# A change to a kernel

A Trainium2 kernel in raw Bass. Each change is traced through the code before it is run; then its result is given, and at the end why.

## The inputs

The reference program's inputs, by name, type and shape:

~~~text
L0_attn_x: float32 [16, 256, 128]
L0_attn_W_qkv: float32 [384, 128]
L0_attn_W_out: float32 [128, 128]
L0_ffn_centroids: float32 [16, 128]
L0_ffn_expert_biases: float32 [16]
L0_ffn_Wr: float32 [16, 128, 128]
L0_ffn_br: float32 [16, 128]
L0_ffn_Ws: float32 [2, 128, 128]
L0_ffn_bs: float32 [2, 128]
L1_attn_ln_gamma: float32 [128]
L1_attn_ln_beta: float32 [128]
L1_attn_w_qkv: float32 [128, 3072]
L1_attn_w_out: float32 [1024, 128]
L1_ffn_w1_w: float32 [512, 128]
L1_ffn_w1_s: float32 [512]
L1_ffn_w2_w: float32 [512, 128]
L1_ffn_w2_s: float32 [512]
L1_ffn_h1_w: float32 [512, 512]
L1_ffn_h1_s: float32 [512]
L1_ffn_h2_w: float32 [512, 512]
L1_ffn_h2_s: float32 [512]
L1_ffn_w3_w: float32 [128, 512]
L1_ffn_w3_s: float32 [128]
~~~

## The kernel

This version passes the check below. Parts that the changes do not touch are left out, as marked.

~~~python
import concourse.bass as bass
from concourse import mybir
from contextlib import ExitStack
def block_kernel(nc, x, w, const, out):
    F32 = mybir.dt.float32
    F32R = mybir.dt.float32r
    U32 = mybir.dt.uint32
    ALU = mybir.AluOpType
    ACT = mybir.ActivationFunctionType
    AX = mybir.AxisListType
    P = 128
    SEQS, LEN, E = x.shape
    T = LEN // P
    EPS = 1e-5
    LA_GROUPS, LA_PER_GROUP, LA_D = 4, 4, 8
# ... lines 16 to 18 left out
    HEADS, D = 16, 64
    PAIRS = HEADS // 2
    INNER = HEADS * D
    BLK = 512
    BLOCKS = 3 * INNER // BLK
    HALF = D // 2
    QUAD = P // HALF
    QUADS = HEADS // QUAD
    HID_T = 512 // P
    LAYERS = 4
    CHUNKS = 4
    CHUNK = SEQS * T // CHUNKS
    LA, MOE, SA, FFN = range(LAYERS)
    ctx = ExitStack()
    with ctx:
        def sb(name, shape, dt=F32):
            return ctx.enter_context(nc.sbuf_tensor(name, shape, dt))
        def sem(name):
            return ctx.enter_context(nc.semaphore(name))
# ... lines 38 to 45 left out
        yn = sb("yn", [P, T, E])
        xa = sb("xa", [P, T, E])
        xn = sb("xn", [P, T, E])
# ... lines 49 to 56 left out
        ysb = sb("ysb", [P, T, E])
        la_qkv = sb("la_qkv", [P, 3 * E])
        la_out = sb("la_out", [P, E])
# ... lines 60 to 62 left out
        br = sb("br", [P, E])
        WsT = sb("WsT", [P, 2, E])
        Wsh = sb("Wsh", [P, E])
# ... lines 66 to 69 left out
        w_out = sb("w_out", [P, PAIRS, E])
        wF = sb("wF", [P, (2 + 2 * HID_T) * HID_T * P])
        w1T, w2T = wF[:, 0:HID_T * P], wF[:, HID_T * P:2 * HID_T * P]
        h1T, h2T = (wF[:, (2 + k * HID_T) * HID_T * P:(2 + (k + 1) * HID_T) * HID_T * P]
                    .rearrange("p (k o) -> p k o", k=HID_T) for k in range(2))
        w3T = sb("w3T", [P, HID_T, E])
        fs = sb("fs", [P, 4, HID_T])
        s1h = sb("s1h", [P, HID_T])
        s12 = sb("s12", [P, HID_T])
        s3 = sb("s3", [P, E])
        first_set, second_set, third_set = ExitStack(), ExitStack(), ExitStack()
        def carver(work, size):
            top = [0]
            def carve(*shape):
                n = 1
                for s in shape:
                    n *= s
                a = work[:, top[0]:top[0] + n]
                top[0] += n
                assert top[0] <= size
                names = "abcde"[:len(shape)]
                if len(shape) > 1:
                    a = a.rearrange(f"p ({' '.join(names)}) -> p {' '.join(names)}",
                                    **{c: s for c, s in zip(names, shape)})
                return a
            return carve
        MOE_WORK, LA_WORK = 3400, 12288
        WrT = first_set.enter_context(nc.sbuf_tensor("WrT", [P, EXPERTS * E], F32))
        moe_work = first_set.enter_context(nc.sbuf_tensor("moe_work", [P, MOE_WORK], F32))
        sel = first_set.enter_context(nc.sbuf_tensor("sel", [P, EXPERTS, P], F32R))
        gT = first_set.enter_context(nc.sbuf_tensor("gT", [P, 2, LEN], F32R))
        br_hi = first_set.enter_context(nc.sbuf_tensor("br_hi", [P, E], F32R))
        br_lo = first_set.enter_context(nc.sbuf_tensor("br_lo", [P, E], F32R))
        la_work = first_set.enter_context(nc.sbuf_tensor("la_work", [P, LA_WORK], F32))
        CHECK = wF.shape[1] // SEQS
        cube = first_set.enter_context(nc.sbuf_tensor("cube", [P, 2, CHECK], F32))
        w_qkv = first_set.enter_context(nc.sbuf_tensor("w_qkv", [P, 3 * INNER], F32))
        first_set.close()
        SECOND = (2 * (2 * PAIRS * LEN + T * INNER) + 3 * QUAD * T * LEN + 2 * PAIRS * LEN + 4 * BLK
                  + 3 * HEADS * T)
        MOE_END = EXPERTS * E + MOE_WORK + EXPERTS * P + 2 * LEN + 2 * E
        assert SECOND >= MOE_END + LA_WORK + 2 * CHECK + 3 * INNER
        work2 = second_set.enter_context(nc.sbuf_tensor("work2", [P, SECOND], F32))
        w_hi = second_set.enter_context(nc.sbuf_tensor("w_hi", [P, 3 * INNER], F32R))
        w_lo = second_set.enter_context(nc.sbuf_tensor("w_lo", [P, 3 * INNER], F32R))
# ... lines 115 to 131 stand in the diff
            for k, (x_, y_) in enumerate(products):
                ins = nc.tensor.matmul(out, x_, y_, start=start and k == 0, stop=stop and k == len(products) - 1)
            return ins
        bank = [ctx.enter_context(nc.psum_tensor(f"bank{b}", [P, BLK], F32)) for b in range(8)]
        Y = bank[0]
        Yt = Y[:, 0:T * E].rearrange("p (t e) -> p t e", t=T)
        NT = Y[:, 256:256 + LEN]
        s_x = [sem(f"s_x{c}") for c in range(CHUNKS)]
        s_ident, s_const = sem("s_ident"), sem("s_const")
        s_w = [sem(f"s_w{l}") for l in range(LAYERS)]
# ... lines 142 to 147 left out
        y_ready = [sem(f"y_ready{l}") for l in range(LAYERS)]
# ... lines 149 to 154 left out
        n_xnT = [None, *(sem(f"n_xnT{r}") for r in range(1, 5))]
# ... lines 156 to 166 left out
        def i_is(i, *ns):
            return isinstance(i, int) and i in ns
        class Chain:
# ... lines 170 to 180 left out
            def end(self):
                assert self.k == self.n, (self.k, self.n)
# ... lines 183 to 200 left out
        def norm_vector(dve, r, ch, y_of, y_count=1, fine=False):
# ... lines 202 to 209 left out
            def post_stats(i, p):
                dve.wait_ge(y_ready[r - 1], (i + 1) * y_count)
# ... lines 212 to 248 left out
            pieces = [*with_aggregate(post_stats), post_apply]
# ... lines 250 to 267 left out
        def norm_tensor(pe, r, i, NT=NT):
            pe.wait_ge(n_xn[r], i + 1)
            pe.wait_ge(n_xnT[r], reached(i))
            for t in range(T):
                ins = nc.tensor.transpose(NT[:, t * P:(t + 1) * P], xn[:, t, :], ident[:, :])
            ins.then_inc(n_tp[r], 1)
        def norm_scalar(act, r, i, NT=NT):
            act.wait_ge(n_tp[r], i + 1)
            if r == 2:
                ins = nc.scalar.activation(seq_cols(XnT, i), NT, ACT.Identity, bias=gb[:, 1:2], scale=gb[:, 0:1])
            else:
                ins = nc.scalar.activation(seq_cols(XnT, i), NT, ACT.Copy)
            ins.then_inc(n_xnT[r], 1)
        def pool_xT(pool, l, i, p):
            last_use, per_seq = ((a_v, 1), (b_sh, 1))[l]
            pool.wait_ge(last_use, reached(per_seq * (i - 1)))
            if l == MOE and i_is(i, 0, 1):
                pool.wait_ge(a_v, SEQS)
                pool.wait_ge(n_xnT[1], i + 1)
            nc.gpsimd.tensor_copy(xT[:, p, :], seq_cols(XnT, i)).then_inc(x_ready[l], 1)
        carve = carver(la_work, LA_WORK)
# ... lines 289 to 295 left out
        at = at_all.rearrange("p (t g j l) -> p t g j l", t=T, g=LA_GROUPS, j=LA_PER_GROUP)
# ... lines 297 to 324 left out
        def la_v_tensor(pe, i, p):
# ... lines 326 to 328 left out
            pe.wait_ge(n_xnT[1], reached(i - 3))
# ... lines 330 to 379 left out
        def la_mask_pool(pool, i, t):
            wait_apart(pool, a_me, tiles_done(i, t), s_nhalf, 1)
            nc.gpsimd.tensor_tensor(at[:, t, 0, :, :], at[:, t, 0, :, :], tri4, ALU.mult).then_inc(a_ma, 1)
# ... lines 383 to 387 left out
        def la_ktok_scalar(act, i):
            act.wait_ge(a_kt, i + 1)
            act.wait_ge(a_sg, reached(i))
            nc.scalar.activation(ktok, KTB, ACT.Copy).then_inc(a_ktok, 1)
# ... lines 392 to 416 left out
        def la_sums_scalar(act, i, t):
            act.wait_ge(a_nd, tiles_done(i, t))
            act.wait_ge(a_tn, reached(T * i + t))
            nc.scalar.activation(nt, NB[:, :], ACT.Copy).then_inc(a_nt, 1)
# ... lines 421 to 442 left out
        def la_turn_scalar(act, i):
            act.wait_ge(a_ot, i + 1)
            act.wait_ge(y_ready[LA], reached(i))
            nc.scalar.activation(oT, TB[:, 0:LEN], ACT.Copy).then_inc(a_oT, 1)
        def la_out_tensor(pe, i):
# ... lines 448 to 451 left out
            ins.then_inc(y_ready[LA], 1)
# ... lines 453 to 502 left out
        carve = carver(moe_work, MOE_WORK)
# ... lines 504 to 528 left out
        y_ready[MOE] = b_main
# ... lines 530 to 593 left out
        def moe_gates_scalar(act, i, p):
# ... lines 595 to 597 left out
            nc.scalar.activation(gT[:, p, :], RB[:, 256:256 + LEN], ACT.Copy).then_inc(b_gs, 1)
# ... lines 599 to 620 left out
        def moe_far_scalar(act, i, k):
            act.wait_ge(b_gk, XPAIRS * i + k + 1)
            act.wait_ge(b_xgp, reached(far_done(i, k) - 1))
            nc.scalar.activation(gs, XB[k % 4][:, :], ACT.Copy).then_inc(b_ge, 1)
# ... lines 625 to 654 left out
        carve = carver(work2, SECOND)
# ... lines 656 to 667 left out
        SB_, PB, VB, OB = bank[1:5], bank[5:7], bank[7], bank[0]
        UB_ = {"q": PB[0], "k": PB[1], "v": VB}
        TURN_BANKS = (PB[0], VB, PB[0], PB[1])
        c_s, c_max, c_exp, c_rec, c_pn, c_pna, c_t, c_pta, c_ptv, c_v, c_oe, c_y = (
            sem(n) for n in ("c_s", "c_max", "c_exp", "c_rec", "c_pn", "c_pna", "c_t", "c_pta", "c_ptv", "c_v", "c_oe", "c_y"))
        c_whi, c_w, c_xhi, c_x = (sem(n) for n in ("c_whi", "c_w", "c_xhi", "c_x"))
        c_junit = sem("c_junit")
        c_jv = sem("c_jv")
        c_js = sem("c_js")
        c_rope = sem("c_rope")
        UNITS_S, ROPES, VS = 3 * QUADS, 2 * QUADS, QUADS
# ... lines 679 to 691 left out
        def sa_input_pool(pool, i, p):
            pool.wait_ge(n_xnT[2], i + 1)
            pool.wait_ge(c_junit, reached(UNITS_S * (i - 1)))
# ... lines 695 to 701 left out
        def sa_first_wait(pe, a, kind):
            k = 3 * a + KINDS.index(kind) - len(FIRST_BANKS)
            if k >= 0:
                a_, kind_ = k // 3, KINDS[k % 3]
                if kind_ == "v":
                    pe.wait_ge(c_js, a_ + 1)
                else:
                    pe.wait_ge(c_jv, ropes_done(0, a_, kind_))
        def sa_unit_tensor(pe, i, p, a, kind, bank_):
# ... lines 711 to 722 left out
            ins.then_inc(c_junit, 1)
        def sa_rope_vector(dve, i, a, kind, bank_, part):
            ru = 2 * a + "qk".index(kind)
            src = bank_[:, :].rearrange("p (s l) -> p s l", s=2)
            if part == 0:
                dve.wait_ge(c_junit, units_done(i, a, kind))
# ... lines 729 to 745 left out
        def sa_v_scalar(act, i, p, a, bank_):
            act.wait_ge(c_junit, units_done(i, a, "v"))
            t, b = a // 2, a % 2
            nc.scalar.activation(V[:, p, t, b * BLK:(b + 1) * BLK], bank_[:, :], ACT.Copy).then_inc(c_js, 1)
        def sa_scores_tensor(pe, i, p, a):
            n = i * QUADS + a
            pe.wait_ge(c_rope, ropes_done(i, a, "k"))
            pe.wait_ge(c_exp, QUAD * n)
            for t in range(T):
                for s in range(2):
                    for j in range(QUAD):
                        rows = slice(j * HALF, (j + 1) * HALF)
                        ins = nc.tensor.matmul(SB_[j][:, t * LEN:(t + 1) * LEN],
                                               QT[rows, p, a, s * LEN + t * P:s * LEN + (t + 1) * P],
                                               KT[rows, p, a, s * LEN:(s + 1) * LEN], start=(s == 0), stop=(s == 1))
                        if t == T - 1 and s == 1:
                            ins.then_inc(c_s, 1)
        def sa_max_vector(dve, i, a, j):
            n = i * QUADS + a
            dve.wait_ge(c_s, QUAD * n + j + 1)
            nc.vector.tensor_reduce(nmax[:, QUAD * a + j, :], SB_[j][:, :].rearrange("p (t k) -> p t k", t=T),
                                    AX.X, ALU.max, negate=True).then_inc(c_max, 1)
        def sa_exp_scalar(act, i, a, j):
            n, h = i * QUADS + a, QUAD * a + j
            act.wait_ge(c_max, QUAD * n + j + 1)
            act.wait_ge(c_t, reached(QUAD * (n - 2) + j + 1))
# ... lines 772 to 774 left out
            ins.then_inc(c_exp, 1)
        def sa_rec_vector(dve, i, a, k):
            n, h = i * QUADS + a, QUAD * a + 2 * k
            dve.wait_ge(c_exp, QUAD * n + 2 * k + 2)
# ... lines 779 to 784 left out
        def sa_norm_scalar(act, i, a, j):
            n, h = i * QUADS + a, QUAD * a + j
            act.wait_ge(c_rec, 2 * n + j // 2 + 1)
            for t in range(T):
                ins = nc.scalar.activation(pr[:, a % 2, j, t, :], pr[:, a % 2, j, t, :], ACT.Copy,
                                           scale=prec[:, h, t:t + 1])
            ins.then_inc(c_pna, 1)
        def sa_turn_tensor(pe, i, a, j):
            n = i * QUADS + a
            pe.wait_ge(c_pn if j == 0 else c_pna, n + 1 if j == 0 else (QUAD - 1) * n + j)
            more = not i_is(i, SEQS - 1)
            if j == 0:
                if more:
                    pe.wait_ge(c_jv, ropes_done(i + 1, a, "q"))
                else:
                    pe.wait_ge(c_ptv, 2 * (n - 1) + 1)
            elif j == 1:
                if more:
                    pe.wait_ge(c_js, VS * (i + 1) + a + 1)
                else:
                    pe.wait_ge(c_pta, 2 * (n - 1) + 2)
            elif j == 2:
                pe.wait_ge(c_pta, 2 * n + 1)
            else:
                if more:
                    pe.wait_ge(c_jv, ropes_done(i + 1, a, "k"))
                else:
                    pe.wait_ge(c_ptv, 2 * (n - 1) + 2)
            for kt in range(T):
                for t in range(T):
                    ins = nc.tensor.transpose(TURN_BANKS[j][:, kt * LEN + t * P:kt * LEN + (t + 1) * P],
                                              pr[:, a % 2, j, t, kt * P:(kt + 1) * P], ident[:, :])
            ins.then_inc(c_t, 1)
        def sa_turn_scalar(act, i, a, j):
            n = i * QUADS + a
            act.wait_ge(c_t, QUAD * n + j + 1)
            act.wait_ge(c_v, reached(2 * (n - 1) + 1))
            nc.scalar.activation(pT[:, j, :, :], TURN_BANKS[j][:, :].rearrange("p (t q) -> p t q", t=T), ACT.Copy)\
                .then_inc(c_pta, 1)
        def sa_turn_vector(dve, i, a, j):
            n = i * QUADS + a
            dve.wait_ge(c_t, QUAD * n + j + 1)
            dve.wait_ge(c_v, reached(2 * (n - 1) + 2))
            nc.vector.tensor_copy(pT[:, j, :, :], TURN_BANKS[j][:, :].rearrange("p (t q) -> p t q", t=T))\
                .then_inc(c_ptv, 1)
        def sa_pv_tensor(pe, i, p, a, k):
            n = i * QUADS + a
            pe.wait_ge(c_pta if k == 0 else c_ptv, 2 * n + 2)
            if k == 0:
                pe.wait_ge(c_oe, reached(n))
                if a == 0:
                    pe.wait_ge(c_js, VS * (i + 1))
            for kt in range(T):
                for e in range(2):
                    h = QUAD * a + 2 * k + e
                    ins = nc.tensor.matmul(OB[e * D:(e + 1) * D, k * LEN:(k + 1) * LEN], V[:, p, kt, h * D:(h + 1) * D],
                                           pT[:, 2 * k + e, kt, :], start=(kt == 0), stop=(kt == T - 1))
            ins.then_inc(c_v, 1)
        def sa_pv_scalar(act, i, p, a):
            act.wait_ge(c_v, 2 * (i * QUADS + a) + 2)
            nc.scalar.activation(oTs[:, p, 2 * a:2 * a + 2, :], OB[:, :].rearrange("p (q l) -> p q l", q=2), ACT.Copy)\
                .then_inc(c_oe, 1)
        def sa_out_tensor(pe, i, p, t, bank_):
            pe.wait_ge(c_oe, (i + 1) * QUADS)
            for q in range(PAIRS):
                ins = nc.tensor.matmul(bank_[:, 0:E], oTs[:, p, q, t * P:(t + 1) * P], w_out[:, q, :],
                                       start=(q == 0), stop=(q == PAIRS - 1))
            ins.then_inc(c_y, 1)
        def sa_out_scalar(act, i, t, bank_):
            act.wait_ge(c_y, T * i + t + 1)
            if t == 0:
                act.wait_ge(n_yn[3], reached(i))
            nc.scalar.activation(ysb[:, t, :], bank_[:, 0:E], ACT.Copy).then_inc(y_ready[SA], 1)
        SA_FIRST_PIECES = [(a, kind) for a in range(QUADS) for kind in "qk"][:ROUNDS[2] * 2]
        SA_FIRST_ROUNDS = SA_FIRST_PIECES[::2]
# ... lines 860 to 879 stand in the diff
            sem(n) for n in ("d_g", "d_u", "d_tanh", "d_gg", "d_h", "d_m1", "d_a1", "d_m2", "d_a2", "d_y"))
        d_whi, d_w, d_xhi, d_x, d_hhi, d_hs, d_fhi, d_fs = (
            sem(n) for n in ("d_whi", "d_w", "d_xhi", "d_x", "d_hhi", "d_hs", "d_fhi", "d_fs"))
# ... lines 883 to 891 stand in the diff
                dve.wait_ge(d_whi, k + 1)
                nc.vector.tensor_tensor(lo, full, hi, ALU.subtract).then_inc(d_w, 1)
        d_square, d_cube, d_excess, d_checked, d_row, d_count, d_ternary = (
            sem(n) for n in ("d_square", "d_cube", "d_excess", "d_checked", "d_row", "d_count", "d_ternary"))
        def ffn_excess_pool(pool, i, p):
            if i_is(i, 0):
                pool.wait_ge(s_w[FFN], 16 * 7)
# ... lines 899 to 906 left out
            row = excess[:, bass.ds(i, 1)] if not isinstance(i, int) else excess[:, i:i + 1]
            act.wait_ge(d_excess, i + 1)
            nc.scalar.activation(cube[:, p, :], cube[:, p, :], ACT.Abs, accum_out=row).then_inc(d_checked, 1)
        def ffn_row_vector(dve):
            dve.wait_ge(d_checked, SEQS)
# ... lines 912 to 919 stand in the diff
            dve.wait_ge(d_count, 1)
# ... lines 921 to 927 stand in the diff
            nc.vector.tensor_copy(xS[0][:, :], seq_cols(XnT, i)).then_inc(d_xhi, 1)
            dve.wait_ge(d_xhi, i + 1)
            nc.vector.tensor_tensor(xS[1][:, :], seq_cols(XnT, i), xS[0][:, :], ALU.subtract).then_inc(d_x, 1)
        def ffn_split_vector(dve, i, m, full, parts, hi_done, done):
# ... lines 932 to 936 left out
        def ffn_in_tensor(pe, i, short=False):
            pe.wait_ge(d_x, i + 1)
            for m in range(2):
                for banks, wS, done, empty in ((GB, w1S, d_g, d_gg), (UB, w2S, d_u, d_h)):
                    pe.wait_ge(empty, reached(2 * (i - 1) + m + 1))
                    for k in range(2):
                        o = slice((2 * m + k) * P, (2 * m + k + 1) * P)
                        ins = split_product(banks[m][:, k * LEN:(k + 1) * LEN], (wS[0][:, o], wS[1][:, o]),
                                            (xS[0][:, :], xS[1][:, :]), True, True, short)
                    ins.then_inc(done, 1)
        def ffn_in_scalar(act, i):
            for m in range(2):
                act.wait_ge(d_g, 2 * i + m + 1)
                act.wait_ge(d_gg, reached(2 * (i - 1) + m + 1))
                for k in range(2):
                    ob = 2 * m + k
                    ins = nc.scalar.activation(tg[:, m, k, :], GB[m][:, k * LEN:(k + 1) * LEN], ACT.Tanh,
                                               scale=s1h[:, ob:ob + 1])
                ins.then_inc(d_tanh, 1)
        def ffn_in_vector(dve, i):
            for m in range(2):
                dve.wait_ge(d_tanh, 2 * i + m + 1)
                dve.wait_ge(d_h, reached(2 * (i - 1) + m + 1))
                nc.vector.scalar_tensor_tensor(gg[:, m, :, :].rearrange("p k l -> p (k l)"),
                                               tg[:, m, :, :].rearrange("p k l -> p (k l)"), 1.0, GB[m][:, :],
# ... lines 962 to 965 left out
                for k in range(2):
                    ob = 2 * m + k
                    ins = nc.vector.scalar_tensor_tensor(hT[:, ob, :], UB[m][:, k * LEN:(k + 1) * LEN],
                                                         s12[:, ob:ob + 1], gg[:, m, k, :], ALU.mult, ALU.mult)
# ... lines 970 to 973 left out
                ffn_split_vector(dve, i, m, hT, hS, d_hhi, d_hs)
        def ffn_product(pe, src, wS, written, emptied, base, short):
            for m in range(2):
                pe.wait_ge(emptied, reached(base + m + 1))
                for k in range(2):
                    o = slice((2 * m + k) * P, (2 * m + k + 1) * P)
                    for kb in range(HID_T):
                        ins = split_product(HB[m][:, k * LEN:(k + 1) * LEN], (wS[0][:, kb, o], wS[1][:, kb, o]),
                                            (src[0][:, kb, :], src[1][:, kb, :]), kb == 0, kb == HID_T - 1,
                                            short)
                ins.then_inc(written, 1)
        def ffn_out_tensor(pe, i):
            pe.wait_ge(d_a2, 2 * (i + 1))
            pe.wait_ge(y_ready[FFN], reached(i))
            if i_is(i, 0):
                pe.wait_ge(n_xnT[3], SEQS)
            for t in range(T):
                for kb in range(HID_T):
                    ins = nc.tensor.matmul(Yt[:, t, :], f2[:, kb, t * P:(t + 1) * P], w3T[:, kb, :],
                                           start=(kb == 0), stop=(kb == HID_T - 1))
            ins.then_inc(d_y, 1)
        def ffn_out_vector(dve, i, p):
            dve.wait_ge(d_y, i + 1)
            nc.vector.tensor_tensor(yf[:, p, :, :], Yt,
                                    s3[:, :].rearrange("p (o e) -> p o e", o=1).to_broadcast([P, T, E]), ALU.mult)\
                .then_inc(y_ready[FFN], 1)
        block = ctx.enter_context(nc.Block())
        @block.sync
        def _(sp):
# ... lines 1003 to 1012 left out
            sp.dma_start(la_qkv[:, :], w["L0_attn_W_qkv"]).then_inc(s_w[LA], 16)
            sp.dma_start(la_out[:, :], w["L0_attn_W_out"]).then_inc(s_w[LA], 16)
# ... lines 1015 to 1018 left out
            for dst, src in ((centT[:, :], w["L0_ffn_centroids"]), (WrT[:, :], w["L0_ffn_Wr"]),
                             (WsT[:, :, :], w["L0_ffn_Ws"]),
                             (ebias[:, :], w["L0_ffn_expert_biases"].to_broadcast([P, EXPERTS]))):
                sp.dma_start(dst, src).then_inc(s_w[MOE], 16)
            for dst, src in ((gb[:, 0:1], w["L1_attn_ln_gamma"]), (gb[:, 1:2], w["L1_attn_ln_beta"]),
                             (w_qkv[:, :], w["L1_attn_w_qkv"]),
                             (w_out[:, :, :], w["L1_attn_w_out"].rearrange("(q p) e -> p q e", p=P))):
                sp.dma_start(dst, src).then_inc(s_w[SA], 16)
            for dst, src in ((w1T, w["L1_ffn_w1_w"]), (w2T, w["L1_ffn_w2_w"]),
# ... lines 1028 to 1032 left out
                sp.dma_start(dst, src).then_inc(s_w[FFN], 16)
# ... lines 1034 to 1038 left out
        def _(pool):
# ... lines 1040 to 1047 left out
            def la_step(i, p):
# ... lines 1049 to 1058 left out
                if i_is(i, 0, 1):
                    pool.wait_ge(s_w[SA], 16 * 4)
# ... lines 1061 to 1083 left out
            pool.wait_ge(n_xnT[1], SEQS)
# ... lines 1085 to 1102 left out
            for a, kind in FIRST_UNITS:
# ... lines 1104 to 1106 left out
                if (a, kind) in SA_FIRST_ROUNDS:
                    norm_pool(pool, 2, SEQS - 1, SA_FIRST_ROUNDS.index((a, kind)))
            def sa_step(i, p):
                more = not (i_is(i, SEQS - 1))
                for a in range(QUADS):
                    two = behind(i, 2)
                    if a == 0 and two is not None:
                        rstd_pool(pool, 3, two, 0)
                    if a == 1 and two is not None:
                        residual_pool(pool, 3, two)
                    if a == 2 and two is not None:
# ... lines 1118 to 1124 stand in the diff
                        sa_rope_pool(pool, i + 1, 1 - p, a, "k")
            over_sequences(pool, sa_step, 4)
            for i in (SEQS - 2, SEQS - 1):
                for k in range(ROUNDS[3]):
                    norm_pool(pool, 3, i, k)
# ... lines 1130 to 1135 left out
        def _(dve):
            chains = [Chain(dve, v_chain[r], n) for r, n in enumerate(
                (norm_marks(0), norm_marks(1), norm_marks(2), norm_marks(3), norm_marks(4)))]
            def run_piece(r, pieces, k, i, p):
                ch = chains[r]
                if k == 0:
                    ch.begin(i)
                ch.i = i
                pieces[k](i, p)
                if k == len(pieces) - 1:
                    ch.end()
# ... lines 1147 to 1159 left out
            def la_step(i, p):
                more, live = not i_is(i, SEQS - 1, SEQS), not i_is(i, SEQS)
# ... lines 1162 to 1164 left out
                if not i_is(i, 0, 1, 2):
                    run_piece(1, n1, 3, i - LA_TURN_LAG, 1 - p)
# ... lines 1167 to 1169 left out
                if not i_is(i, 0, 1):
                    run_piece(1, n1, 0, i - LA_LAG, p)
                if more:
# ... lines 1173 to 1175 left out
                if not i_is(i, 0, 1):
                    run_piece(1, n1, 1, i - LA_LAG, p)
                if more:
# ... lines 1179 to 1182 left out
                if not i_is(i, 0, 1):
                    run_piece(1, n1, 2, i - LA_LAG, p)
# ... lines 1185 to 1190 left out
            dve.wait_ge(s_w[MOE], 16 * 4)
# ... lines 1192 to 1196 left out
            run_piece(1, n1, 3, SEQS - 2, 0)
# ... lines 1198 to 1200 left out
            for k in range(len(n1)):
                run_piece(1, n1, k, SEQS - 1, 1)
# ... lines 1203 to 1209 left out
            def moe_step(i, p):
                for what, part in MOE_ORDER:
                    if what == "norm" and not i_is(i, 0):
                        run_piece(2, n2, part, i - 1, 1 - p)
# ... lines 1214 to 1221 left out
                    if what == "pair":
# ... lines 1223 to 1228 left out
            for a, kind in FIRST_UNITS:
                if kind == "v":
                    continue
                for part in range(2):
                    sa_rope_vector(dve, 0, a, kind, first_bank(a, kind), part)
                if (a, kind) in SA_FIRST_PIECES:
                    k = SA_FIRST_PIECES.index((a, kind))
# ... lines 1236 to 1241 stand in the diff
                    last = before(i, p, a)
                    more = not i_is(i, SEQS - 1)
                    for j in range(2):
                        sa_max_vector(dve, i, a, j)
                    if last:
                        for j in range(2, 4):
                            sa_turn_vector(dve, last[0], last[2], j)
                    for j in range(2, 4):
                        sa_max_vector(dve, i, a, j)
                    sa_rec_vector(dve, i, a, 0)
                    if more:
                        for part in range(2):
                            sa_rope_vector(dve, i + 1, a, "q", UB_["q"], part)
                    sa_rec_vector(dve, i, a, 1)
# ... lines 1256 to 1263 stand in the diff
                        run_piece(3, n3, k, of, p if back == 2 else 1 - p)
# ... lines 1265 to 1285 stand in the diff
                if more:
                    ffn_input_vector(dve, i + 1)
                for m in range(2):
                    dve.wait_ge(d_a1, 2 * i + m + 1)
                    if m == 0:
                        dve.wait_ge(d_m2, reached(2 * i))
                    ffn_split_vector(dve, i, m, f1, f1S, d_fhi, d_fs)
                if more:
                    ffn_in_vector(dve, i + 1)
                if behind:
                    ffn_out_vector(dve, i - 1, 1 - p)
                    run_piece(4, n4, 0, i - 1, 1 - p)
                    run_piece(4, n4, 1, i - 1, 1 - p)
            over_sequences(dve, ffn_step)
            ffn_out_vector(dve, SEQS - 1, 1)
            for k in range(len(n4)):
                run_piece(4, n4, k, SEQS - 1, 1)
        @block.scalar
        def _(act):
# ... lines 1305 to 1310 left out
            def la_step(i, p):
                more, live = not i_is(i, SEQS - 1, SEQS), not i_is(i, SEQS)
# ... lines 1313 to 1316 left out
                if not i_is(i, 0, 1, 2):
                    norm_scalar(act, 1, i - LA_TURN_LAG, TB[:, 0:LEN])
                if more:
# ... lines 1320 to 1325 left out
                if more:
# ... lines 1327 to 1335 left out
            norm_scalar(act, 1, SEQS - 2, TB[:, 0:LEN])
            moe_gates_scalar(act, 0, 0)
            norm_scalar(act, 1, SEQS - 1, TB[:, 0:LEN])
            act.wait_ge(s_w[SA], 16 * 4)
# ... lines 1340 to 1343 left out
            def moe_step(i, p):
                more = not i_is(i, SEQS - 1, SEQS)
                if not i_is(i, 0, 1):
                    norm_scalar(act, 2, i - 2)
                if more:
# ... lines 1349 to 1353 left out
                if more:
# ... lines 1355 to 1357 left out
            for a in range(QUADS):
                sa_v_scalar(act, 0, 0, a, first_bank(a, "v"))
            norm_scalar(act, 2, SEQS - 1)
            def sa_step(i, p):
                for a in range(QUADS):
                    last = before(i, p, a)
                    for j in range(QUAD):
                        sa_exp_scalar(act, i, a, j)
                        if j == 1 and not i_is(i, SEQS - 1):
# ... lines 1367 to 1394 stand in the diff
                    for k in range(2):
                        ob = 2 * m + k
                        ins = nc.scalar.activation(dst[:, ob, :], HB[m][:, k * LEN:(k + 1) * LEN], ACT.Gelu,
                                                   scale=fs[:, 2 + product, ob:ob + 1])
                    ins.then_inc(done, 1)
            def ffn_step(i, p):
                act.wait_ge(d_fs, reached(2 * i))
                gelu(i, 0, f1, d_m1, d_a1)
# ... lines 1403 to 1408 stand in the diff
            over_sequences(act, ffn_step)
        @block.tensor
        def _(pe):
            pe.wait_ge(s_ident, 16)
            for c in range(CHUNKS):
                first_turn_tensor(pe, c)
            pe.wait_ge(z_xnT, CHUNKS)
            pe.wait_ge(s_w[LA], 32)
# ... lines 1417 to 1419 left out
            def la_step(i, p):
                more, live = not i_is(i, SEQS - 1, SEQS), not i_is(i, SEQS)
# ... lines 1422 to 1427 left out
                if not i_is(i, 0, 1, 2):
                    pe.wait_ge(a_state, i)
                    norm_tensor(pe, 1, i - LA_TURN_LAG, TB)
                if more:
# ... lines 1432 to 1436 left out
                if i_is(i, SEQS - 1, SEQS):
                    pe.wait_ge(n_xnT[1], i - LA_TURN_LAG + 1)
# ... lines 1439 to 1449 left out
            pe.wait_ge(s_w[MOE], 16 * 4)
# ... lines 1451 to 1454 left out
            norm_tensor(pe, 1, SEQS - 2, TB)
            moe_gates_tensor(pe, 0, 0)
            norm_tensor(pe, 1, SEQS - 1, TB)
            pe.wait_ge(n_xnT[1], SEQS)
# ... lines 1459 to 1468 left out
            def moe_step(i, p):
                more = not i_is(i, SEQS - 1)
                moe_shared_tensor(pe, i, p)
                for k in range(XPAIRS):
# ... lines 1473 to 1475 left out
                    elif more:
                        moe_spread_tensor(pe, i + 1, 1 - p, k - 4)
                    if k == 0 and not i_is(i, 0, 1):
                        norm_tensor(pe, 2, i - 2)
                    if k == 2 and more:
# ... lines 1481 to 1484 left out
            norm_tensor(pe, 2, SEQS - 2)
            pe.wait_ge(c_w, BLOCKS)
            for a, kind in FIRST_UNITS:
                sa_first_wait(pe, a, kind)
                for p in range(2):
                    if first_bank(a, kind) is YB_M[p]:
                        pe.wait_ge(n_yn[2], SEQS - 1 + p)
                sa_unit_tensor(pe, 0, 0, a, kind, first_bank(a, kind))
            norm_tensor(pe, 2, SEQS - 1)
# ... lines 1494 to 1548 stand in the diff
                    ffn_product(pe, hS, h1S, d_m1, d_a2, 2 * (i - 1), short)
                    if not i_is(i, SEQS - 1):
                        ffn_in_tensor(pe, i + 1, short)
# ... lines 1552 to 1563 stand in the diff
            with pe.Else():
                ffn_steps(False)
            pe.end_ifs()
            ffn_out_tensor(pe, SEQS - 1)
_WEIGHTS = {
# ... lines 1569 to 1572 left out
    "L0_ffn_Wr": lambda a: a.transpose(2, 0, 1).reshape(a.shape[2], -1),
# ... lines 1574 to 1587 left out
def _quads(a):
    heads = a[:, :2048].reshape(128, 2, 4, 4, 2, 32).transpose(0, 1, 2, 4, 3, 5).reshape(128, 2048)
    laid = a.copy()
    laid[:, :2048] = heads
    return laid
# ... lines 1593 to 1610 left out
def kernel(**inputs):
# ... lines 1612 to 1617 left out
    def given(name, a):
        a = np.ascontiguousarray(a)
        arrays[f"in_{name}"] = a
        return nc.dram_tensor(f"in_{name}", a.shape, mb.dt.from_np(a.dtype), kind="ExternalInput").ap()
    x = given("x", np.asarray(inputs["L0_attn_x"]))
    w = {n: given(n, lay(np.asarray(inputs[n]))) for n, lay in _WEIGHTS.items()}
    scales = np.stack([np.asarray(inputs[f"L1_ffn_{n}_s"]).reshape(4, 128) for n in ("w1", "w2", "h1", "h2")])
    w["L1_ffn_scales"] = given("L1_ffn_scales", scales.transpose(2, 0, 1))
    const = {n: given(n, a) for n, a in _constants(np).items()}
    shape = inputs["L0_attn_x"].shape
    out = nc.dram_tensor("out_0", shape, mb.dt.float32, kind="ExternalOutput").ap()
# ... lines 1629 to 1631 left out
~~~

## The check

Each version is built for the chip and then run in the instruction-level simulator with its race detector on. The run must end, and the outputs must be finite and agree with the reference within bounds. A version can fail by a data race, a semaphore race, a deadlock, NaN or inf, wrong values, a read of memory that it has not written, or a refusal by the build. The simulator fills memory that was never written with NaN and refuses most reads of bytes that still belong to an earlier tile.

## Change 1, to the kernel above

~~~diff
--- before.py
+++ after.py
@@ -115,17 +115,37 @@
         sx_hi = second_set.enter_context(nc.sbuf_tensor("sx_hi", [P, 2, LEN], F32R))
         sx_lo = second_set.enter_context(nc.sbuf_tensor("sx_lo", [P, 2, LEN], F32R))
         second_set.close()
-        THIRD = 2 * 2 * 2 * LEN + 3 * HID_T * LEN + 2 * T * E
-        work3 = third_set.enter_context(nc.sbuf_tensor("work3", [P, THIRD], F32))
-        def pair(name, *shape):
-            return [third_set.enter_context(nc.sbuf_tensor(f"{name}_{part}", [P, *shape], F32R))
-                    for part in ("hi", "lo")]
-        h2S = pair("h2", HID_T, HID_T * P)
-        hS, f1S = pair("fh", HID_T, LEN), pair("ff", HID_T, LEN)
-        third_set.enter_context(nc.sbuf_tensor("gap", [P, SECOND - THIRD - 2 * (HID_T * HID_T * P + 2 * HID_T * LEN)],
-                                               F32))
-        w1S, w2S = pair("w1", HID_T * P), pair("w2", HID_T * P)
-        h1S, xS = pair("h1", HID_T, HID_T * P), pair("fx", LEN)
+        PR, OTS = 0, 3 * QUAD * T * LEN
+        V_ = OTS + 2 * PAIRS * LEN + 3 * HEADS * T
+        QT_ = V_ + 2 * T * INNER
+        KT_ = QT_ + 2 * QUADS * 2 * LEN
+        RC_ = KT_ + 2 * QUADS * 2 * LEN
+        laid = [0]
+        def third(name, at, *shape, dt=F32):
+            n = 1
+            for s in shape:
+                n *= s
+            if at > laid[0]:
+                third_set.enter_context(nc.sbuf_tensor(f"{name}_gap", [P, at - laid[0]], F32))
+            assert at >= laid[0]
+            laid[0] = at + n
+            return third_set.enter_context(nc.sbuf_tensor(name, [P, *shape], dt))
+        HALF_FF = HID_T * LEN
+        f1 = third("f1", PR, HID_T, LEN)
+        f2 = third("f2", PR + HALF_FF, HID_T, LEN)
+        f1S = [third(f"ff_{part}", PR + (2 + n) * HALF_FF, HID_T, LEN, dt=F32R) for n, part in enumerate(("hi", "lo"))]
+        yf = third("yf", PR + 4 * HALF_FF, 2, T, E)
+        tg = third("tg", OTS, 2, 2, LEN)
+        gg = third("gg", OTS + 4 * LEN, 2, 2, LEN)
+        hS = [third(f"fh_{part}", V_ + n * HALF_FF, HID_T, LEN, dt=F32R) for n, part in enumerate(("hi", "lo"))]
+        h2S = [third(f"h2_{part}", at, HID_T, HID_T * P, dt=F32R) for at, part in ((QT_, "hi"), (KT_, "lo"))]
+        hT = third("hT", RC_, HID_T, LEN)
+        w1S, w2S = ([third(f"{name}_{part}", SECOND + (2 * m + n) * HID_T * P, HID_T * P, dt=F32R)
+                     for n, part in enumerate(("hi", "lo"))] for m, name in enumerate(("w1", "w2")))
+        H1_ = SECOND + 4 * HID_T * P
+        h1S = [third(f"h1_{part}", H1_ + n * HID_T * HID_T * P, HID_T, HID_T * P, dt=F32R)
+               for n, part in enumerate(("hi", "lo"))]
+        xS = [third(f"fx_{part}", H1_ + 2 * HID_T * HID_T * P + n * LEN, LEN, dt=F32R) for n, part in enumerate(("hi", "lo"))]
         third_set.close()
         def split_product(out, a, b, start, stop, a_short=False):
             products = ((a[1], b[0]), (a[0], b[1]), (a[0], b[0]))[1 if a_short else 0:]
@@ -860,20 +880,14 @@
         SA_INPUT_SLOT = 1
         SA_PIECES = {3: (0, 1), 0: (1, 2), 1: (2, 2), 2: (3, 2)}
         SA_Y_SLOTS, SA_NT_SLOT = (1, 2), 3
-        YB = SB_[2]
+        def out_bank(i):
+            return PB[1] if i_is(i, SEQS - 1) else SB_[2]
         def before(i, p, a):
             if a > 0:
                 return i, p, a - 1
             return None if i_is(i, 0) else (i - 1, 1 - p, QUADS - 1)
         def behind(i, back):
             return None if isinstance(i, int) and i < back else i - back
-        carve = carver(work3, THIRD)
-        tg = carve(2, 2, LEN)
-        gg = carve(2, 2, LEN)
-        hT = carve(HID_T, LEN)
-        f1 = carve(HID_T, LEN)
-        f2 = carve(HID_T, LEN)
-        yf = carve(2, T, E)
         GB, UB = (bank[1], bank[3]), (bank[2], bank[4])
         HB = bank[5:7]
         d_g, d_u, d_tanh, d_gg, d_h, d_m1, d_a1, d_m2, d_a2, d_y = (
@@ -883,9 +897,9 @@
         ffn_weights = [(w1T, w1S[0][:, :], w1S[1][:, :]), (w2T, w2S[0][:, :], w2S[1][:, :])]
         for full, parts in ((h1T, h1S), (h2T, h2S)):
             ffn_weights += [(full[:, k, :], parts[0][:, k, :], parts[1][:, k, :]) for k in range(HID_T)]
-        def ffn_weights_scalar(act, pieces):
+        def ffn_weights_pool(pool, pieces):
             for k in pieces:
-                nc.scalar.activation(ffn_weights[k][1], ffn_weights[k][0], ACT.Copy).then_inc(d_whi, 1)
+                nc.gpsimd.tensor_copy(ffn_weights[k][1], ffn_weights[k][0]).then_inc(d_whi, 1)
         def ffn_weights_vector(dve, pieces):
             for k in pieces:
                 full, hi, lo = ffn_weights[k]
@@ -912,8 +926,6 @@
             nc.vector.tensor_reduce(ternary_row[:, :], excess[:, :], AX.X, ALU.add).then_inc(d_row, 1)
         def ffn_count_tensor(pe):
             pe.wait_ge(d_row, 1)
-            pe.wait_ge(c_js, SEQS * VS)
-            pe.wait_ge(c_pta, 2 * QUADS * SEQS)
             nc.tensor.matmul(VB[0:1, 0:1], ternary_row[:, :], tri[:, P - 1:P], start=True, stop=True)\
                 .then_inc(d_count, 1)
         def ffn_ternary_vector(dve):
@@ -921,7 +933,7 @@
             nc.vector.tensor_scalar(ternary[:, :], VB[0:1, 0:1], 0.0, None, ALU.is_equal)\
                 .then_inc(d_ternary, 1)
         EARLY = 2 + HID_T
-        EARLY_SLOTS = {0: (0, 1), 1: (2, 3), 2: (4, 5)}
+        WEIGHT_SLOTS = ((0, 1, 2), (3, 4, 5), (6, 7), (8, 9))
         def ffn_input_vector(dve, i):
             dve.wait_ge(n_xnT[3], i + 1)
             dve.wait_ge(d_u, reached(2 * i))
@@ -1118,7 +1130,15 @@
                         rstd_pool(pool, 3, two, 1)
                     if a == SA_INPUT_SLOT and not i_is(i, SEQS - 2, SEQS - 1):
                         sa_input_pool(pool, i + 2, p)
+                    if i_is(i, SEQS - 1):
+                        if a == 0:
+                            pool.wait_ge(s_w[FFN], 16 * 7)
+                            pool.wait_ge(c_junit, SEQS * UNITS_S)
+                            pool.wait_ge(c_exp, QUAD * QUADS * (SEQS - 1))
+                        ffn_weights_pool(pool, WEIGHT_SLOTS[a][:1])
                     sa_norm_pool(pool, i, a, 0)
+                    if i_is(i, SEQS - 1):
+                        ffn_weights_pool(pool, WEIGHT_SLOTS[a][1:])
                     if more:
                         sa_rope_pool(pool, i + 1, 1 - p, a, "q")
                     if more:
@@ -1236,6 +1256,7 @@
                     for piece in ((k // 2 * 3, k // 2 * 3 + 1) if k % 2 == 0 else (k // 2 * 3 + 2,)):
                         run_piece(2, n2, piece, SEQS - 1, 1)
             ffn_row_vector(dve)
+            ffn_ternary_vector(dve)
             n3 = norm_vector(dve, 3, chains[3], lambda p: ysb, T)
             def sa_step(i, p):
                 for a in range(QUADS):
@@ -1256,8 +1277,10 @@
                     if more:
                         for part in range(2):
                             sa_rope_vector(dve, i + 1, a, "k", UB_["k"], part)
-                    elif a in EARLY_SLOTS:
-                        ffn_weights_vector(dve, EARLY_SLOTS[a])
+                    else:
+                        if a == QUADS - 1:
+                            ffn_input_vector(dve, 0)
+                        ffn_weights_vector(dve, WEIGHT_SLOTS[a])
                     k, back = SA_PIECES[a]
                     of = behind(i, back)
                     if of is not None:
@@ -1265,21 +1288,16 @@
             over_sequences(dve, sa_step, 4)
             for j in range(2, 4):
                 sa_turn_vector(dve, SEQS - 1, QUADS - 1, j)
-            for k in range(1, len(n3)):
-                run_piece(3, n3, k, SEQS - 2, 0)
             nc.vector.tensor_scalar(s1h[:, :], fs[:, 0, :], 0.5, None, ALU.mult).then_inc(s_fs, 1)
             dve.wait_ge(s_fs, 1)
             nc.vector.tensor_tensor(s12[:, :], s1h[:, :], fs[:, 1, :], ALU.mult).then_inc(s_fs, 1)
             dve.wait_ge(s_fs, 2)
-            ffn_input_vector(dve, 0)
-            ffn_ternary_vector(dve)
-            run_piece(3, n3, 0, SEQS - 1, 1)
+            run_piece(3, n3, 1, SEQS - 2, 0)
             ffn_in_vector(dve, 0)
-            run_piece(3, n3, 1, SEQS - 1, 1)
-            ffn_weights_vector(dve, range(EARLY, EARLY + HID_T // 2))
-            run_piece(3, n3, 2, SEQS - 1, 1)
-            ffn_weights_vector(dve, range(EARLY + HID_T // 2, EARLY + HID_T))
-            run_piece(3, n3, 3, SEQS - 1, 1)
+            for k in range(2, len(n3)):
+                run_piece(3, n3, k, SEQS - 2, 0)
+            for k in range(len(n3)):
+                run_piece(3, n3, k, SEQS - 1, 1)
             n4 = norm_vector(dve, 4, chains[4], lambda p: yf[:, p, :, :])
             def ffn_step(i, p):
                 more, behind = not i_is(i, SEQS - 1), not i_is(i, 0)
@@ -1367,28 +1385,22 @@
                             sa_v_scalar(act, i + 1, 1 - p, a, UB_["v"])
                     sa_norm_scalar(act, i, a, 1)
                     if a == SA_NT_SLOT and behind(i, 2) is not None:
-                        norm_scalar(act, 3, i - 2, YB[:, 0:LEN])
+                        norm_scalar(act, 3, i - 2, out_bank(i)[:, 0:LEN])
                     for j in range(2, 4):
                         sa_norm_scalar(act, i, a, j)
                     if a in SA_Y_SLOTS and not i_is(i, 0):
-                        sa_out_scalar(act, i - 1, SA_Y_SLOTS.index(a), YB)
+                        sa_out_scalar(act, i - 1, SA_Y_SLOTS.index(a), out_bank(i))
                     for j in range(2):
                         sa_turn_scalar(act, i, a, j)
                     if last:
                         sa_pv_scalar(act, *last)
-                    if i_is(i, SEQS - 1) and a in EARLY_SLOTS:
-                        if a == 0:
-                            act.wait_ge(s_w[FFN], 16 * 7)
-                            act.wait_ge(c_junit, SEQS * UNITS_S)
-                        ffn_weights_scalar(act, EARLY_SLOTS[a])
             over_sequences(act, sa_step, 4)
-            sa_pv_scalar(act, SEQS - 1, 1, QUADS - 1)
-            for t in range(T):
-                sa_out_scalar(act, SEQS - 1, t, SB_[2 + t])
-            norm_scalar(act, 3, SEQS - 2, SB_[0][:, 0:LEN])
             act.wait_ge(s_fs, 2)
             ffn_in_scalar(act, 0)
-            ffn_weights_scalar(act, range(EARLY, EARLY + HID_T))
+            sa_pv_scalar(act, SEQS - 1, 1, QUADS - 1)
+            act.wait_ge(c_y, T * SEQS)
+            for t in range(T):
+                sa_out_scalar(act, SEQS - 1, t, VB[:, t * E:(t + 1) * E])
             def gelu(i, product, dst, written, done):
                 for m in range(2):
                     act.wait_ge(written, 2 * i + m + 1)
@@ -1403,6 +1415,7 @@
                 if not (i_is(i, SEQS - 1)):
                     ffn_in_scalar(act, i + 1)
                 if i_is(i, 0):
+                    norm_scalar(act, 3, SEQS - 2)
                     norm_scalar(act, 3, SEQS - 1)
                 act.wait_ge(d_y, reached(i))
                 gelu(i, 1, f2, d_m2, d_a2)
@@ -1494,55 +1507,69 @@
             pe.wait_ge(c_jv, ROPES)
             pe.wait_ge(c_js, VS)
             pe.wait_ge(n_xnT[2], SEQS)
+            ffn_count_tensor(pe)
             def sa_step(i, p):
                 for a in range(QUADS):
                     n = i * QUADS + a
                     last = before(i, p, a)
                     more = not i_is(i, SEQS - 1)
-                    sa_scores_tensor(pe, i, p, a)
+                    if more or a == 0:
+                        sa_scores_tensor(pe, i, p, a)
                     if last:
-                        for j in range(2, 4):
-                            sa_turn_tensor(pe, last[0], last[2], j)
+                        sa_turn_tensor(pe, last[0], last[2], 2)
+                        if not more and a - 1 in SA_Y_SLOTS:
+                            pe.wait_ge(y_ready[SA], T * (i - 1) + SA_Y_SLOTS.index(a - 1) + 1)
+                        sa_turn_tensor(pe, last[0], last[2], 3)
+                    if i_is(i, 0) and a == 0:
+                        pe.wait_ge(d_ternary, 1)
                     if more:
                         pe.wait_ge(c_pta, reached(2 * n))
                         sa_unit_tensor(pe, i + 1, 1 - p, a, "v", UB_["v"])
+                    if last:
+                        sa_pv_tensor(pe, *last, 0)
                     if more:
                         pe.wait_ge(c_ptv, reached(2 * (n - 1) + 1))
                         sa_unit_tensor(pe, i + 1, 1 - p, a, "q", UB_["q"])
                         pe.wait_ge(c_ptv, reached(2 * (n - 1) + 2))
                         sa_unit_tensor(pe, i + 1, 1 - p, a, "k", UB_["k"])
                     if last:
-                        for k in range(2):
-                            sa_pv_tensor(pe, *last, k)
+                        sa_pv_tensor(pe, *last, 1)
                     if a in SA_Y_SLOTS and not i_is(i, 0):
-                        pe.wait_ge(c_exp, QUAD * n + 3)
-                        sa_out_tensor(pe, i - 1, 1 - p, SA_Y_SLOTS.index(a), YB)
+                        if more:
+                            pe.wait_ge(c_exp, QUAD * n + 3)
+                        else:
+                            pe.wait_ge(c_ptv, 2 * n)
+                        sa_out_tensor(pe, i - 1, 1 - p, SA_Y_SLOTS.index(a), out_bank(i))
                     if a == SA_NT_SLOT and behind(i, 2) is not None:
-                        pe.wait_ge(c_exp, QUAD * n + 3)
-                        norm_tensor(pe, 3, i - 2, YB)
+                        if more:
+                            pe.wait_ge(c_exp, QUAD * n + 3)
+                        else:
+                            pe.wait_ge(c_ptv, 2 * n)
+                        norm_tensor(pe, 3, i - 2, out_bank(i))
+                    if not more:
+                        if a < QUADS - 1:
+                            sa_scores_tensor(pe, i, p, a + 1)
+                        else:
+                            pe.wait_ge(d_w, 2)
+                            pe.wait_ge(c_exp, QUAD * QUADS * SEQS)
+                            ffn_in_tensor(pe, 0)
                     for j in range(2):
                         sa_turn_tensor(pe, i, a, j)
-                    if a in SA_Y_SLOTS and not i_is(i, 0):
+                    if more and a in SA_Y_SLOTS and not i_is(i, 0):
                         pe.wait_ge(y_ready[SA], T * (i - 1) + SA_Y_SLOTS.index(a) + 1)
-                    if a == SA_NT_SLOT and behind(i, 2) is not None:
+                    if more and a == SA_NT_SLOT and behind(i, 2) is not None:
                         pe.wait_ge(n_xnT[3], i - 1)
             over_sequences(pe, sa_step, 4)
-            for j in range(2, 4):
-                sa_turn_tensor(pe, SEQS - 1, QUADS - 1, j)
+            sa_turn_tensor(pe, SEQS - 1, QUADS - 1, 2)
+            pe.wait_ge(n_xnT[3], SEQS - 2)
+            sa_turn_tensor(pe, SEQS - 1, QUADS - 1, 3)
             for k in range(2):
                 sa_pv_tensor(pe, SEQS - 1, 1, QUADS - 1, k)
-            pe.wait_ge(c_exp, QUAD * QUADS * SEQS)
+            pe.wait_ge(c_pta, 2 * QUADS * SEQS)
             for t in range(T):
-                sa_out_tensor(pe, SEQS - 1, 1, t, SB_[2 + t])
-            norm_tensor(pe, 3, SEQS - 2, SB_[0])
-            ffn_count_tensor(pe)
+                sa_out_tensor(pe, SEQS - 1, 1, t, VB[:, t * E:(t + 1) * E])
             pe.wait_ge(d_w, EARLY)
-            pe.wait_ge(n_xnT[3], SEQS - 1)
-            pe.wait_ge(y_ready[SA], T * SEQS)
-            pe.wait_ge(c_pta, 2 * QUADS * SEQS)
             pe.wait_ge(c_ptv, 2 * QUADS * SEQS)
-            pe.wait_ge(c_oe, QUADS * SEQS)
-            ffn_in_tensor(pe, 0)
             def ffn_steps(short):
                 def ffn_step(i, p):
                     pe.wait_ge(d_hs, 2 * (i + 1))
@@ -1552,12 +1579,12 @@
                     if not i_is(i, 0):
                         ffn_out_tensor(pe, i - 1)
                     if i_is(i, 0):
+                        norm_tensor(pe, 3, SEQS - 2)
                         norm_tensor(pe, 3, SEQS - 1)
                         pe.wait_ge(d_w, EARLY + HID_T)
                     pe.wait_ge(d_fs, 2 * (i + 1))
                     ffn_product(pe, f1S, h2S, d_m2, d_a1, 2 * i, short)
                 over_sequences(pe, ffn_step)
-            pe.wait_ge(d_ternary, 1)
             is_ternary = pe.value_load(ternary[0:1, 0:1], min_val=0, max_val=1)
             with pe.If(is_ternary):
                 ffn_steps(True)
~~~

### Trace

1. Hunks in order.
 - Third set: `work3` and the `pair` tensors become `third(...)` tensors at fixed word offsets over `work2`, `w_hi`/`w_lo` and `sx_hi`.
 - `YB` becomes `out_bank(i)`: PB[1] for the last sequence, else SB_[2]. The carves of `tg`…`yf` go.
 - The FFN hi copies move from ACT to Pool (`d_whi`).
 - `ffn_count_tensor` loses its `c_js` and `c_pta` waits. `EARLY_SLOTS` becomes `WEIGHT_SLOTS`.
 - Pool: weight copies in the last SA step.
 - DVE: ternary early, `ffn_input_vector(0)` in slot 3, the r=3 pieces reordered around `ffn_in_vector(0)`.
 - ACT: `ffn_in_scalar(0)` before the last PV; last SA output from VB; `norm_scalar(3, SEQS-2)` into `ffn_step(0)`.
 - PE: count early, PV 0 before the q unit, last-step scores one slot ahead, `ffn_in_tensor(0)` in slot 3, `norm_tensor(3, SEQS-2)` into `ffn_step(0)`, `d_ternary` wait moved.

2. Offsets, with LEN=256, T=2, E=128, HID_T=4. OTS=6144, V_=10336, QT_=14432, KT_=18528, RC_=22624, and SECOND=24672=RC_+2048. `f1`, `f2`, `f1S` fill 0–4096, `yf` ends at 4608, `tg`/`gg` fill 6144–8192, `hS` ends at 12384, `h2S` halves end at 16480 and 20576, `hT` ends at 23648. `w1S`/`w2S` end at 26720, `h1S` at 30816, `xS` at 31328. The second set ends at 24672+6144+1024=31840. The offsets ascend, so the asserts hold and the build has room. The carve order of `work2` is left out; the sizes match `pr`+`pT`, `oTs`+statistics, V, QT, KT and rope scratch.

3. Does `ffn_weights_pool` overwrite live data? It waits `c_junit, SEQS * UNITS_S`, so every unit has finished with `w_hi`/`w_lo`, and `c_exp, QUAD * QUADS * (SEQS - 1)`, so the scores of SEQS-2 have read the parity-0 halves of QT and KT. The last sequence uses parity 1. Both operands are SBUF, legal for GpSimd. The slots give 3+3+2+2=10 increments of `d_whi`, in index order, and DVE waits `k + 1`. Closed.

4. Does `xS` hit `sx_hi` while a unit reads it? DVE reaches `ffn_input_vector(dve, 0)` after waiting in `sa_rope_vector` on the last k unit of SEQS-1. That wait closes it.

5. Early count. PE has waited `c_jv, ROPES` and `c_js, VS`, so the first units in their banks are evacuated. At i=0, a=0 there is no `last`, so VB is next written by the v unit, behind `pe.wait_ge(d_ternary, 1)`. DVE runs row then ternary, and PE's count needs only `d_row`. No cycle, and the later `value_load` follows that same PE wait.

6. Last SA step, L=SEQS-1, n=4L+a. Slot 0: scores 0, turns 2 and 3 of (L-1,3), PV, scores 1 after `c_exp` 16L+4, turns 0 and 1. Slot 1: turns 2, 3 of (L,0), PV, then `c_ptv, 2 * n` empties bank 6 before `sa_out_tensor` writes it. Slot 2's turn 3 into bank 6 waits `y_ready[SA]` at T(L-1)+1, which ACT raises in slot 1. Slot 3 does the same at +2. Question: can DVE's `sa_turn_vector` in slot 2 block the ACT copy it needs? ACT's copy waits `n_yn[3]` at L-1, which concerns sequence L-2, whose earlier pieces sit in DVE slots 0 and 1. No backward edge appears there.

7. `ffn_in_tensor(0)` writes banks 1–4 after `c_exp, QUAD * QUADS * SEQS`, so max and exp reads are over; `d_w` 2 and `d_x` 1 come from DVE slot 3. The final SA outputs go to VB after `c_pta, 2 * QUADS * SEQS`; ACT waits `c_y, T * SEQS` before reading, so it does not touch the bank while PE writes the second half. `tg` overlays `oTs` parity 0, read by the outputs of L-1 in slots 1 and 2, before `d_g`. The Trainium skill's TensorE page says matmuls complete in program order, so `d_g` covers them.

8. After the loops. DVE does turns 2 and 3, the scales, piece 1 of SEQS-2, `ffn_in_vector(0)`, pieces 2 and 3 of SEQS-2, then
`for k in range(len(n3)): run_piece(3, n3, k, SEQS - 1, 1)`
and only then `ffn_step(0)` with `ffn_input_vector(dve, i + 1)`. ACT does `ffn_in_scalar(0)`, the last PV copy and the two outputs, which feed the SEQS-1 statistics. So far each producer is reachable.

9. The moved transpose. `norm_tensor` reads `xn[:, t, :]`, and `xn = sb("xn", [P, T, E])` holds one sequence with no parity. The `xn` of SEQS-1 therefore cannot be written until the transposes of SEQS-2 have read it. PE now issues them at:
`ffn_in_tensor(pe, i + 1, short)` … `if i_is(i, 0): norm_tensor(pe, 3, SEQS - 2)`.
With i=0, `ffn_in_tensor(1)` starts with `pe.wait_ge(d_x, i + 1)`, that is `d_x` ≥ 2. So the transposes of SEQS-2 come after the second `d_x`.

10. Who raises `d_x` to 2? Only `ffn_input_vector(1)`, in DVE's `ffn_step(0)`, behind all four r=3 pieces of SEQS-1 on the same queue. The final piece is `pre_apply`. The lines of its body are left out. The schedule points to it as the writer of `xn`: DVE runs piece 3 of `two` in slot 2, beside Pool's second `rstd_pool`, and PE transposes that sequence in slot 3 after `n_xn`.

11. Question: can `pre_apply` of SEQS-1 finish before the SEQS-2 transposes? If it guards `xn`, it waits for a count (`n_tp[3]` or `n_xnT[3]`) that only `norm_tensor(3, SEQS-2)` leads to. Cycle: DVE piece 3 of SEQS-1 → PE transposes of SEQS-2 → PE `ffn_in_tensor(1)` waiting `d_x` ≥ 2 → DVE `ffn_input_vector(1)` → DVE piece 3 of SEQS-1. Without a guard, DVE would overwrite `xn` before PE reads it, a race that the former order also had to exclude for every earlier sequence; a guard is therefore nearly certain.

12. Does the former order avoid the cycle? It issued `norm_tensor(pe, 3, SEQS - 2, SB_[0])` before any FFN step, so only the SEQS-1 transposes lay behind `d_x` ≥ 2, and no later r=3 write of `xn` needed those. The change moved one sequence across the wait while DVE's order still puts all SEQS-1 pieces first. A guard placed in a Pool round that feeds piece 3 closes the same cycle. Only a writer of `xn` that no DVE piece waits for would escape.

13. Remaining places. `f1`, `f2` and `f1S` overlay `pr` and are written after `d_m1`/`d_m2`, behind the last turns; `yf` overlays `pT` behind the last PV. HB banks 5 and 6 are free after `c_ptv, 2 * QUADS * SEQS`. These close.

14. Ranking: steps 9–12 give a wait cycle at the first FFN step, on every schedule, with unseen lines only deciding where the guard sits. A race on `xn` is the weaker alternative. The forecast is a hang: PE stopped at `d_x` ≥ 2 and DVE in the last piece of the final r=3 norm.

Verdict before the run: it deadlocks (chance of passing: 7 in 100).

### Result

The version deadlocked.

~~~text
DeadlockException: Deadlock detected!
simulate(): machine quiescent with 10 timeline(s) still parked — deadlock:
  Core 0: DVE waits for PE, PE waits for DVE.
  The program has branches, so an instruction said to be still to come may never run.
  Core 0: DVE is stuck at I-4112 (TensorScalarPtr, kernel.py:262): n_tp3 (Sem152) is 14 and must be >= 15. PE I-11115 (Matmult, kernel.py:292) would add 1, but comes 19 instructions after I-11092, where PE is stuck; 3 more instructions would add to it.
  Core 0: PE is stuck at I-11092 (EventSemaphore, just before kernel.py:153): d_x (Sem240) is 1 and must be >= 2. DVE I-4118 (TensorTensor, kernel.py:942) would add 1, but comes 4 instructions after I-4112, where DVE is stuck; 4 more instructions would add to it.
  Core 0: PL is stuck at I-1267 (TensorScalarPtr, kernel.py:277): n_stats4 (Sem133) is 0 and must be >= 1. DVE I-4200 (BNStatsAggregate, kernel.py:228) would add 1, but comes 53 instructions after I-4112, where DVE is stuck; 5 more instructions would add to it.
  Core 0: SP is stuck at I-12561 (FusedRegOps, just before kernel.py:1048): n_x4 (Sem145) is 0 and must be >= 1. PL I-1271 (TensorTensor, kernel.py:283) would add 1, but comes 2 instructions
~~~

## Trying a fix

Steps 9 to 11 found it: DVE's last r=3 piece for SEQS-1 wants n_tp3 at 15, held at 14; PE is at d_x 1 of 2. The SEQS-2 transposes must precede `ffn_in_tensor(pe, i + 1, short)`; bank 0 is already free after the first hidden product.

~~~diff
--- before.py
+++ after.py
@@ -1575,4 +1575,6 @@
                     pe.wait_ge(d_hs, 2 * (i + 1))
                     ffn_product(pe, hS, h1S, d_m1, d_a2, 2 * (i - 1), short)
+                    if i_is(i, 0):
+                        norm_tensor(pe, 3, SEQS - 2)
                     if not i_is(i, SEQS - 1):
                         ffn_in_tensor(pe, i + 1, short)
@@ -1580,5 +1582,4 @@
                         ffn_out_tensor(pe, i - 1)
                     if i_is(i, 0):
-                        norm_tensor(pe, 3, SEQS - 2)
                         norm_tensor(pe, 3, SEQS - 1)
                         pe.wait_ge(d_w, EARLY + HID_T)
~~~

The transposes need only `n_xn[3]` of SEQS-2, which DVE reaches without `d_x` 2, and `n_xnT[3]` at 14, already waited for. `sa_out_tensor` waited for the last `c_oe`, so bank 0 is empty. ACT reads it after `ffn_in_scalar(1)`, which PE can now feed, and the SEQS-1 transposes wait for that read. The remaining risk is a race in the later FFN steps that the hang hid. Chance of passing: 85 in 100.

The patched version passed the check.

The run confirms that the hang is gone and that no later race shows; the patched version was not run on a chip. The patch cures the fault. It gives up a little of the change: PE's second FFN input now follows the SEQS-2 transposes and their `n_xn[3]` wait. Ahead of `with pe.If(is_ternary):` would likely serve too. That the stuck DVE piece is the last one rests on left-out lines.

## Why change 1 failed

The rule comes from the code's in-order streams and counted waits: a wait cannot be met by an increment queued behind a wait that depends on it. Before change 1, the SEQS-2 transposes stood ahead of every FFN input, and that protected these lines. A chip would hang too (not run): the debugging page of the Trainium skill names unsatisfiable semaphore waits as a cause of hangs.

The trace in hindsight. Step 7 has a false statement, and it did not decide the case: step 7 says that `d_w` 2 comes from DVE slot 3, but `WEIGHT_SLOTS[0]` is `(0, 1, 2)`, so DVE raises `d_w` past 2 in slot 0; only `d_x` 1 comes from slot 3. Steps 9 to 12 decided the case, and their cycle holds. Step 10 took the writer of `xn`, and step 11 the guard, from left-out lines. The message settles the guard: it is on `n_tp3`, and DVE waits there. That also removes the race offered as the alternative in step 14; the patched version leaves the guard as it is, and no such race was reported.

To carry over. When an instruction that raises a count is moved behind a wait, check whether whatever raises the awaited count must first wait for that instruction, as here, where DVE had to see the single-buffered `xn` read before it could go on to raise `d_x`.
